# A change to a kernel

A Trainium2 kernel in Tile for eight cores. Each change is traced through the code before it is run; then its result is given, and at the end why.

## The inputs

From the reference program:

~~~python
kernel_name = 'mk_seq_postln_d1_jaxref_r8_20e676'
_drawn_inputs = setup_float32
def setup_float32(seed: int=0):
    np.random.seed(seed)
    _w = jnp.asarray
    def _L0_attn_setup():
        import jax, jax.numpy as jnp
        import numpy as np
        N_HEAD = 32
        ROPE_BASE = 10000.0
        def _rope_cos_sin(T, n_elem, dtype):
            theta = 1.0 / ROPE_BASE ** (jnp.arange(0, n_elem, 2, dtype=dtype) / n_elem)
            seq_idx = jnp.arange(T, dtype=dtype)
            idx_theta = jnp.outer(seq_idx, theta)
            idx_theta2 = jnp.concatenate([idx_theta, idx_theta], axis=-1)
            return (jnp.cos(idx_theta2), jnp.sin(idx_theta2))
        def _apply_rope(x, cos, sin):
            d2 = x.shape[-1] // 2
            rot = jnp.concatenate([-x[..., d2:], x[..., :d2]], axis=-1)
            return x * cos + rot * sin
        key = jax.random.key(0)
        k1, k2, k3, k4 = jax.random.split(key, 4)
        B, T, C = (1, 256, 512)
        s_in = 1.0 / np.sqrt(C)
        return {'x': jax.random.normal(k1, (B, T, C), jnp.float32), 'w_attn': jax.random.normal(k2, (3 * C, C), jnp.float32) * s_in, 'w_proj': jax.random.normal(k3, (C, C), jnp.float32) * s_in, 'adapter_wte': jax.random.normal(k4, (10, C), jnp.float32), 'gating': jnp.ones((1,), jnp.float32)}
    _L0_attn_in = _L0_attn_setup()
    def _L0_ffn_setup():
        import jax, jax.numpy as jnp
        import numpy as np
        TOP_K = 2
        SCALING = 32.0 / 64.0
        key = jax.random.key(0)
        ks = jax.random.split(key, 6)
        Bsz, S, Din, Dout, R, E = (4, 256, 512, 512, 64, 16)
        x = jax.random.normal(ks[0], (Bsz, S, Din), dtype=jnp.float32)
        base_w = jax.random.normal(ks[1], (Dout, Din), dtype=jnp.float32) * 0.02
        base_b = jax.random.normal(ks[2], (Dout,), dtype=jnp.float32) * 0.02
        A = jax.random.normal(ks[3], (R, Din), dtype=jnp.float32) * (1.0 / np.sqrt(Din))
        B = jax.random.normal(ks[4], (E, Dout, R), dtype=jnp.float32) * 0.02
        router_w = jax.random.normal(ks[5], (E, Din), dtype=jnp.float32) * 0.02
        return {'x': x, 'base_w': base_w, 'base_b': base_b, 'A': A, 'B': B, 'router_w': router_w}
    _L0_ffn_in = _L0_ffn_setup()
    _d = {'L0_attn_x': _L0_attn_in['x'], 'L0_attn_w_attn': _L0_attn_in['w_attn'], 'L0_attn_w_proj': _L0_attn_in['w_proj'], 'L0_attn_adapter_wte': _L0_attn_in['adapter_wte'], 'L0_attn_gating': _L0_attn_in['gating'], 'L0_ffn_base_w': _L0_ffn_in['base_w'], 'L0_ffn_base_b': _L0_ffn_in['base_b'], 'L0_ffn_A': _L0_ffn_in['A'], 'L0_ffn_B': _L0_ffn_in['B'], 'L0_ffn_router_w': _L0_ffn_in['router_w']}
    _x0 = _d['L0_attn_x']
    _d['L0_attn_x'] = jax.random.normal(jax.random.fold_in(jax.random.key(0), 1), (2, 1024, 512), dtype=_x0.dtype)
    del _x0
    return _d
def setup_float32(seed=0):
    import zlib
    import numpy as np
    out = dict(_drawn_inputs(seed))
    spreads = {}
    factors = {'L0_ffn_base_b': 3.179}
    for name, (base, spread) in spreads.items():
        noise = np.random.default_rng([zlib.crc32(name.encode()), seed]).standard_normal(out[name].shape)
        drawn = base * np.exp(spread * noise) if base else spread * noise
        out[name] = jnp.asarray(drawn.astype(out[name].dtype))
    for name, factor in factors.items():
        out[name] = (out[name] * factor).astype(out[name].dtype)
    return out
def setup_inputs():
    return {k: jnp.asarray(v).astype(jnp.bfloat16) for k, v in setup_float32(0).items()}
~~~

## The kernel

This version passes the check below. Parts that the changes do not touch are left out, as marked.

~~~python
import numpy as np
import ml_dtypes
import concourse.bass as bass
from concourse import mybir
from concourse.libnrt import (
    PhysicalAddress,
    get_dma_mask_from_physical,
    logical_to_physical_core_id,
)
BF = mybir.dt.bfloat16
F32 = mybir.dt.float32
I32 = mybir.dt.int32
U32 = mybir.dt.uint32
AF = mybir.ActivationFunctionType
ALU = mybir.AluOpType
AX = mybir.AxisListType
ET = mybir.EngineType
GROUPS = [list(range(8))]
BLOCKS = [(0, 512), (512, 512)]
CHUNKS = [(0, 512, 0), (512, 384, 1), (896, 128, 1)]
LIMIT = 280.0 * 280.0
NEG = -1.0e30
WARM = 8
FILL = [(1, 2), (1, 1), (1, 1)]
def input_shard_spec():
    return {"L0_attn_x": ("core_a", None, None)}
def _np_bf(a):
    return np.ascontiguousarray(a).astype(ml_dtypes.bfloat16)
def _constants():
    eye = np.eye(128, dtype=np.float32)
    rot = np.zeros((128, 256), np.float32)
# ... lines 32 to 63 left out
    amask = np.zeros((128, 4), np.float32)
# ... lines 65 to 87 left out
    f[:, 3] = ((np.arange(128) % 32) == 17).astype(np.float32)
    f[:, 4:20] = np.arange(16)[None, :]
    f[:, 20] = f[:, 3] * NEG
    return _np_bf(early), _np_bf(late), _np_bf(tab), f
def kernel(tc, ins, outs):
    nc = tc.nc
    with tc.sbuf_pool(name="sb", bufs=1) as pool, tc.sbuf_pool(name="rot", bufs=2) as rot, tc.psum_pool(
        name="ps", bufs=1
    ) as pp:
        with tc.manual_schedule(engines={ET.PE, ET.Activation, ET.DVE, ET.Pool, ET.SP}):
            _body(tc, nc, ins, outs, pool, rot, pp)
class Fill:
    def __init__(self):
        self.q = []
        self.held = False
    def add(self, *gens):
        self.q.extend(gens)
    def step(self, n=1):
        while n > 0 and self.q:
            g = self.q[0]
            try:
                v = next(g)
                n -= 1
            except StopIteration:
                self.q.pop(0)
                continue
            if v == "r" and len(self.q) > 1:
                self.q[0], self.q[1] = self.q[1], self.q[0]
    def drain(self):
        while self.q:
            self.step()
def _body(tc, nc, ins, outs, pool, rot, pp):
    PE, ACT, DVE, PO, SP = nc.tensor, nc.scalar, nc.vector, nc.gpsimd, nc.sync
    c_early, c_late, c_tab, c_f = _constants()
    NE, NL = c_early.shape[1], c_late.shape[1]
# ... lines 123 to 126 left out
    d_mbig = nc.inline_tensor(
        _np_bf(np.where(np.arange(896)[None, :] - 384 > np.arange(128)[:, None], NEG, 0.0)), name="c_mbig"
    )
    x = ins["L0_attn_x"]
    w = ins["L0_attn_w_attn"]
    NC = len(CHUNKS)
    cst = pool.tile([128, NE], BF, name="cst")
    cl = pool.tile([128, NL], BF, name="cl")
    tab = pool.tile([128, 1024], BF, name="tab")
    mbig = pool.tile([128, 896], BF, name="mbig")
    cf = pool.tile([128, 21], F32, name="cf")
    xt = pool.tile([128, 8, 512], BF, name="xt")
    wn = pool.tile([128, 3, 512], BF, name="wn")
    wte = pool.tile([10, 512], BF, name="wte")
    gat = pool.tile([128, 1], BF, name="gat")
    xres = pool.tile([128, NC, 512], BF, name="xres")
    w2n = pool.tile([128, 4, 128], BF, name="w2n")
    bn = pool.tile([128, 4, 2, 64], BF, name="bn")
    arn = pool.tile([128, 512], BF, name="arn")
    rtn = pool.tile([16, 512], BF, name="rtn")
    biasb = pool.tile([128, 512], BF, name="biasb")
# ... lines 148 to 176 left out
    for ci, (c0, cn, _) in enumerate(CHUNKS):
        T = cn // 4
# ... lines 179 to 188 left out
    amask = cl[:, o : o + 4]; o += 4
# ... lines 190 to 194 left out
    eps = cf[:, 0:1]
    mcol = cf[:, 1:2]
    ocol = cf[:, 2:3]
    hcol = cf[:, 3:4]
    hbig = cf[:, 20:21]
    iota16 = cf[:, 4:20]
    warm = pool.tile([128, 1], F32, name="warm")
    wz = pool.tile([128, 512], BF, name="wz")
# ... lines 203 to 205 left out
    xT = pool.tile([128, 4, 1024], BF, name="xT")
    wqT = pool.tile([128, 4, 256], BF, name="wqT")
    wkT = pool.tile([128, 4, 256], BF, name="wkT")
    wvT = pool.tile([128, 4, 128], BF, name="wvT")
    qa = [pool.tile([128, 1024], BF, name=f"qa{g}") for g in range(2)]
    ka = [pool.tile([128, 1024], BF, name=f"ka{g}") for g in range(2)]
    kd = [pool.tile([128, 1024], BF, name=f"kd{g}") for g in range(2)]
    odiag = [pool.tile([128, 1024], BF, name=f"odiag{g}") for g in range(2)]
    for g in range(2):
        PO.memset(odiag[g][:], 0.0)
    vaug = pool.tile([128, 8, 8, 32], BF, name="vaug")
    PO.memset(vaug[:, :, :, 16:32], 1.0)
    nmax = pool.tile([128, 1], F32, name="nmax")
    PO.memset(nmax[:], 0.0)
    acol = pool.tile([128, 1], F32, name="acol")
    PO.memset(acol[:], 1.0)
    combp = pool.tile([128, 128], BF, name="combp")
    PO.memset(combp[:], 0.0)
    SP.dma_start(out=mbig[:], in_=d_mbig[:, :])
    SP.dma_start(out=biasb[:], in_=ins["L0_ffn_base_b"][:].partition_broadcast(128))
    wteT = pool.tile([128, 4, 8, 10], BF, name="wteT")
    akb = [pool.tile([128, 4, 10], BF, name=f"akb{g}") for g in range(2)]
    avb = pool.tile([80, 128], BF, name="avb")
    oa = pool.tile([128, 1024], BF, name="oa")
    wsh = pool.tile([128, 1024], BF, name="wsh")
    wall = pool.tile([128, 8, 1024], BF, name="wall")
    AT = pool.tile([128, 4, 128], BF, name="AT")
    RT = pool.tile([128, 4, 16], BF, name="RT")
    gbuf = [pool.tile([128, 8, 512], BF, name=f"gbuf{c}") for c in range(NC)]
    ysend = [pool.tile([128, 8, cn // 4], BF, name=f"ysend{c}") for c, (_, cn, _) in enumerate(CHUNKS)]
    yrecv = [pool.tile([128, 8, cn // 4], BF, name=f"yrecv{c}") for c, (_, cn, _) in enumerate(CHUNKS)]
    for gb in gbuf:
        PO.memset(gb[:], 0.0)
    wpT = lambda i: wall[:, i, 0:512]
    bwT = lambda i: wall[:, 4 + i, 0:512]
    BT = lambda p: wall[:, p, 512:1024]
    obank = pp.tile([128, 512], F32, name="obank")
    def mt(dtype=F32):
        return pp.tile([128, 512 if dtype == F32 else 1024], dtype, name="m", tag="m", bufs=1)
    def st(dtype=F32):
        return pp.tile([128, 1024 if dtype == F32 else 2048], dtype, name="s", tag="s", bufs=3)
    def warmup(n):
        t = mt()
        for _ in range(n):
            PE.matmul(t[:], lhsT=wz[:, 0:128], rhs=wz[:], start=True, stop=True)
    def prep_w():
        for s, dst in ((1, wkT), (0, wqT)):
            t = st()
            for kt in range(4):
                PE.matmul(t[:, kt * 256 : kt * 256 + 256], lhsT=wn[:, s, kt * 128 : kt * 128 + 128],
                          rhs=rotm, start=True, stop=True)
            DVE.tensor_copy(dst[:, 0:2, :].rearrange("p a b -> p (a b)"), t[:, 0:512])
            ACT.copy(dst[:, 2:4, :].rearrange("p a b -> p (a b)"), t[:, 512:1024])
    def prep_wv(al):
        t = al(BF)
        for kt in range(4):
            PE.transpose(t[:, kt * 128 : kt * 128 + 128], wn[:, 2, kt * 128 : kt * 128 + 128], ident)
        DVE.tensor_copy(wvT[:].rearrange("p a b -> p (a b)"), t[:, 0:512])
    def xtrans(bi, al, act):
        c0, cn = BLOCKS[bi]
        t0 = c0 // 128
        for half in range(2):
            t = al(BF)
            tt = t[:, 0:1024].rearrange("p (k i c) -> p k i c", k=4, i=2)
            for i in range(2):
                for kt in range(4):
                    PE.transpose(tt[:, kt, i, :], xt[:, t0 + 2 * half + i, kt * 128 : kt * 128 + 128], ident)
            dst = xT[:, :, c0 + 256 * half : c0 + 256 * half + 256]
            src = tt.rearrange("p k i c -> p k (i c)")
            if act == 2:
                ACT.copy(dst, src)
            elif act:
                ACT.copy(dst[:, 2:4], src[:, 2:4])
                DVE.tensor_copy(dst[:, 0:2], src[:, 0:2])
            else:
                DVE.tensor_copy(dst, src)
            yield
    flags = {}
    def proj_qk(bi, al, first):
        c0, cn = BLOCKS[bi]
        sq = [rot.tile([128, 512], BF, name=f"sq{i}") for i in range(4)]
        kc = [rot.tile([128, 512], BF, name=f"kc{g}") for g in range(2)]
        def raw(wT, dst, off, g, s):
            t = al()
            for kt in range(4):
                PE.matmul(t[:, 0:cn], lhsT=wT[:, kt, g * 128 : g * 128 + 128],
                          rhs=xT[:, kt, c0 : c0 + cn], start=kt == 0, stop=kt == 3)
                if kt == 1 and not first:
                    yield
            if first:
                ACT.activation(s[:, 0:cn], t[:, 0:cn], AF.Square)
            DVE.tensor_tensor(out=dst[:, off : off + cn], in0=t[:, 0:cn], in1=tab[:, c0 : c0 + cn], op=ALU.mult)
            yield
        def fold(g):
            t = al()
            PE.matmul(t[:, 0:cn], lhsT=dupsum, rhs=kc[g][:, 0:cn], start=True, stop=True)
            if first:
                ACT.copy(ka[g][:, c0 : c0 + cn], t[:, 0:cn])
                DVE.tensor_copy(kd[g][:, c0 : c0 + cn], t[:, 0:cn])
            else:
                DVE.tensor_copy(ka[g][:, c0 : c0 + cn], t[:, 0:cn])
                PO.tensor_copy(kd[g][:, c0 : c0 + cn], ka[g][:, c0 : c0 + cn])
                PO.tensor_tensor(out=sq[2 + g][:, 0:cn], in0=kc[g][:, 0:cn], in1=kc[g][:, 0:cn], op=ALU.mult)
                PO.tensor_tensor(out=sq[g][:, 0:cn], in0=qa[g][:, c0 : c0 + cn], in1=qa[g][:, c0 : c0 + cn], op=ALU.mult)
            yield
        for g in range(2):
            yield from raw(wkT, kc[g], 0, g, sq[2 + g])
        if first:
            yield from fold(0)
        yield from raw(wqT, qa[0], c0, 0, sq[0])
        if first:
            yield from fold(1)
        yield from raw(wqT, qa[1], c0, 1, sq[1])
        if not first:
            for g in range(2):
                yield from fold(g)
        if first:
            oq, ok = ones_k, ones_k
        else:
            oq, ok = ones_q, ones_q
        return sq, oq, ok
    def vproj(bi, al, act=False):
        c0, cn = BLOCKS[bi]
        t0, nt = c0 // 128, cn // 128
        t = al()
        for i in range(nt):
            for kt in range(4):
                PE.matmul(t[:, i * 128 : i * 128 + 128], lhsT=xT[:, kt, c0 + i * 128 : c0 + i * 128 + 128],
                          rhs=wvT[:, kt, :], start=kt == 0, stop=kt == 3)
            if i == 1:
                yield "h"
        (ACT.copy if act else DVE.tensor_copy)(vaug[:, t0 : t0 + nt, :, 0:16], t[:, 0:cn].rearrange("p (t h d) -> p t h d", t=nt, h=8))
        yield
    def bound(bi, al, sqs):
        sq, oq, ok = sqs
        c0, cn = BLOCKS[bi]
        DVE.memset(nmax[0:64, :], 0.0)
        t = al()
        for i in range(4):
            PE.matmul(t[32 * i : 32 * i + 32, 0:cn], lhsT=oq if i < 2 else ok, rhs=sq[i][:, 0:cn], start=True, stop=True)
        mx = rot.tile([128, 1], F32, name="mx")
        DVE.tensor_reduce(out=mx[:], in_=t[:, 0:cn], axis=AX.X, op=ALU.max)
        nb = rot.tile([128, 1], BF, name="nb")
        DVE.tensor_tensor(out=nb[:], in0=nmax[:], in1=mx[:], op=ALU.max)
        DVE.tensor_copy(nmax[:], nb[:])
        yield
        t = al(BF)
        PE.transpose(t[0:1, 0:128], nb[:], ident)
        m2 = rot.tile([1, 2], F32, name="m2")
        DVE.tensor_reduce(out=m2[:], in_=t[0:1, 0:128].rearrange("p (a b) -> p a b", a=2), axis=AX.X, op=ALU.max)
        flag = rot.tile([1, 1], I32, name="flag")
        DVE.tensor_scalar(out=flag[:], in0=m2[:, 0:1], scalar1=m2[:, 1:2], scalar2=LIMIT, op0=ALU.mult, op1=ALU.is_gt)
        if bi:
            DVE.tensor_tensor(out=flag[:], in0=flag[:], in1=flags[bi - 1][:], op=ALU.max)
        flags[bi] = flag
        yield
    def adapter_prep():
        t = mt(BF)
        for kt in range(4):
            PE.transpose(t[:, kt * 10 : kt * 10 + 10], wte[:, kt * 128 : kt * 128 + 128], ident[0:10, 0:10])
        DVE.tensor_copy(wteT[:], t[:, 0:40].rearrange("p (k a) -> p k a", k=4).unsqueeze(2).to_broadcast([128, 4, 8, 10]))
        gatf = pool.tile([128, 1], F32, name="gatf")
        DVE.tensor_copy(gatf[:], gat[:])
        yield
        t = mt()
        for g in range(2):
            for kt in range(4):
                PE.matmul(t[:, g * 10 : g * 10 + 10], lhsT=wkT[:, kt, g * 128 : g * 128 + 128],
                          rhs=wteT[:, kt, 0, :], start=kt == 0, stop=kt == 3)
        akt = pool.tile([128, 20], BF, name="akt")
        DVE.tensor_copy(akt[:], t[:, 0:20])
        yield
        t = mt()
        for kt in range(4):
            PE.matmul(t[0:80, 0:128], lhsT=wteT[:, kt, :, :].rearrange("p a b -> p (a b)"), rhs=wvT[:, kt, :],
                      start=kt == 0, stop=kt == 3)
        DVE.scalar_tensor_tensor(out=avb[:], in0=t[0:80, 0:128], scalar=gatf[0:80, :], in1=vmask[0:80, :],
                                 op0=ALU.mult, op1=ALU.mult)
        yield
        t = mt()
        PE.matmul(t[:, 0:20], lhsT=duptop, rhs=akt[:], start=True, stop=True)
        for g in range(2):
            DVE.scalar_tensor_tensor(out=akb[g][:], in0=t[:, g * 10 : g * 10 + 10].unsqueeze(1).to_broadcast([128, 4, 10]),
                                     scalar=acol[:], in1=amask.unsqueeze(2).to_broadcast([128, 4, 10]),
                                     op0=ALU.mult, op1=ALU.mult)
        yield
    def adapter_block(bi):
        c0, cn = BLOCKS[bi]
        t0, nt = c0 // 128, cn // 128
        t = mt()
        pa = rot.tile([128, 4, 8, 10], F32, name="pa")
        mx = rot.tile([128, 4, 8], F32, name="amx")
        for i in range(nt):
            for g in range(2):
                PE.matmul(t[:, i * 80 + g * 40 : i * 80 + g * 40 + 40],
                          lhsT=qa[g][:, c0 + i * 128 : c0 + i * 128 + 128],
                          rhs=akb[g][:].rearrange("p a b -> p (a b)"), start=True, stop=True)
        v = t[:, 0 : nt * 80].rearrange("p (t h k) -> p t h k", t=nt, h=8)
        DVE.tensor_reduce(out=mx[:, 0:nt], in_=v, axis=AX.X, op=ALU.max)
        DVE.tensor_tensor(out=pa[:, 0:nt], in0=v, in1=mx[:, 0:nt].unsqueeze(3).to_broadcast([128, nt, 8, 10]), op=ALU.subtract)
        yield
        pe_ = rot.tile([128, 4, 8, 10], BF, name="pe_")
        ACT.activation(pe_[:, 0:nt].rearrange("p t h k -> p (t h k)"), pa[:, 0:nt].rearrange("p t h k -> p (t h k)"),
                       AF.Exp, scale=1.0 / float(np.sqrt(512.0)))
        yield
        sm = rot.tile([128, 4, 8], F32, name="asm")
        DVE.tensor_reduce(out=sm[:, 0:nt], in_=pe_[:, 0:nt], axis=AX.X, op=ALU.add)
        DVE.reciprocal(sm[:, 0:nt], sm[:, 0:nt])
        pn = rot.tile([128, 4, 8, 10], BF, name="pn")
        DVE.tensor_tensor(out=pn[:, 0:nt], in0=pe_[:, 0:nt], in1=sm[:, 0:nt].unsqueeze(3).to_broadcast([128, nt, 8, 10]), op=ALU.mult)
        yield
        t = mt(BF)
        for i in range(nt):
            PE.transpose(t[0:80, i * 128 : i * 128 + 128], pn[:, i].rearrange("p h k -> p (h k)"), ident)
        paT = rot.tile([80, 512], BF, name="paT")
        DVE.tensor_copy(paT[:, 0:cn], t[0:80, 0:cn])
        yield
        t = mt()
        PE.matmul(t[:, 0:cn], lhsT=avb[:], rhs=paT[:, 0:cn], start=True, stop=True)
        DVE.tensor_copy(oa[:, c0 : c0 + cn], t[:, 0:cn])
        yield
    def wprep():
        t = mt(BF)
        for ot in range(4):
            PE.transpose(t[:, ot * 128 : ot * 128 + 128], w2n[:, ot, :], ident)
            PE.transpose(t[:, 512 + ot * 128 : 512 + ot * 128 + 128], bn[:, ot].rearrange("p e r -> p (e r)"), ident)
        DVE.tensor_copy(wsh[:], t[:])
        with tc.collective(replica_groups=GROUPS, shared_outs=[wall[:]], sems=1, alternate_barrier_sems=True) as cc:
            (r,) = cc.sems
            inc = cc.remote_dma_broadcast_einops(wall[:], wsh[:], remote_sem=r, repeat="R p f -> S p R f")
            cc.wait_inc(r, inc, acquire=[wall[:]])
        yield
        t = mt(BF)
        for it in range(4):
            PE.transpose(t[:, it * 128 : it * 128 + 128], arn[:, it * 128 : it * 128 + 128], ident)
        for it in range(4):
            PE.transpose(t[:, 512 + it * 16 : 512 + it * 16 + 16], rtn[:, it * 128 : it * 128 + 128], ident[0:16, 0:16])
        DVE.tensor_copy(AT[:].rearrange("p a b -> p (a b)"), t[:, 0:512])
        DVE.tensor_copy(RT[:].rearrange("p a b -> p (a b)"), t[:, 512:576])
        yield
    def guard(bi):
        c0, cn = BLOCKS[bi]
        t0, nt = c0 // 128, cn // 128
        rv = nc.values_load(flags[bi][0:1, 0:1], skip_runtime_bounds_check_because="the flag is 0 or 1")
        with tc.If(rv > 0):
            DVE.tensor_copy(acol[:], mcol)
            for g in range(2):
                t = st()
                PE.matmul(t[:, 0:cn], lhsT=sumonly, rhs=qa[g][:, c0 : c0 + cn], start=True, stop=True)
                DVE.tensor_scalar(out=qa[g][:, c0 : c0 + cn], in0=t[:, 0:cn], scalar1=hcol, scalar2=None, op0=ALU.add)
                DVE.tensor_scalar(out=ka[g][:, 0 : c0 + cn], in0=ka[g][:, 0 : c0 + cn], scalar1=mcol, scalar2=ocol,
                                  op0=ALU.mult, op1=ALU.add)
                DVE.tensor_scalar(out=kd[g][:, c0 : c0 + cn], in0=kd[g][:, c0 : c0 + cn], scalar1=0.0, scalar2=hbig,
                                  op0=ALU.mult, op1=ALU.add)
            with tc.For_i(0, nt, 1) as i:
                off = i * 128 + c0
                qi = rot.tile([128, 2, 128], BF, name="g_qi", bufs=1)
                ki = rot.tile([128, 2, 128], BF, name="g_ki", bufs=1)
                qh = rot.tile([128, 2, 4, 128], BF, name="g_qh", bufs=1)
                vi = rot.tile([128, 8, 32], BF, name="g_vi", bufs=1)
                mi = rot.tile([128, 512], BF, name="g_mi", bufs=1)
                mp = rot.tile([128, 2, 4, 32], BF, name="g_mp", bufs=1)
                mq = rot.tile([128, 1], F32, name="g_mq", bufs=1)
                am = amask.unsqueeze(2).to_broadcast([128, 4, 128])
                for g in range(2):
                    DVE.tensor_copy(qi[:, g, :], qa[g][:, bass.ds(off, 128)])
                    DVE.tensor_copy(ki[:, g, :], ka[g][:, bass.ds(off, 128)])
                    DVE.tensor_tensor(out=qh[:, g], in0=qi[:, g, :].unsqueeze(1).to_broadcast([128, 4, 128]), in1=am, op=ALU.mult)
                DVE.tensor_copy(vi[:], vaug[:, bass.ds(i + t0, 1), :, :].rearrange("p a h d -> p (a h) d"))
                DVE.tensor_copy(mi[:], mbig[:, bass.ds(384 - i * 128, 512)])
# ... lines 476 to 486 left out
                for g in range(2):
# ... lines 488 to 497 left out
                    pd = rot.tile([128, 4, 128], BF, name="g_pd", bufs=1)
                    ACT.activation(pd[:].rearrange("p a b -> p (a b)"), t[:, 0:512], AF.Exp, scale=0.25)
                    t = st()
                    for j in range(4):
                        PE.matmul(t[:, j * 128 : j * 128 + 128], lhsT=vi[:, 4 * g : 4 * g + 4, :].rearrange("p a b -> p (a b)"),
                                  rhs=pd[:, j, :], start=True, stop=True)
                    for j in range(4):
                        DVE.tensor_copy(odiag[g][32 * j : 32 * j + 32, bass.ds(off, 128)],
                                        t[32 * j : 32 * j + 32, j * 128 : j * 128 + 128])
    def units(ci):
        c0, cn, _ = CHUNKS[ci]
        t0, nt = c0 // 128, cn // 128
        segs = [(kt, 0, cn) for kt in range(t0)] + [(t0 + i, i * 128, cn - i * 128) for i in range(nt)]
        out, cur, used = [], [], 0
        for kt, q0, n in segs:
            while n:
                diag = kt >= t0 and q0 == (kt - t0) * 128
                m = min(128 if diag else n, 512 - used)
                cur.append((kt, q0, m, used, diag))
                q0, n, used = q0 + m, n - m, used + m
                if used == 512:
                    out.append((512, cur))
                    cur, used = [], 0
        if cur:
            out.append((used, cur))
        return out
    osb = {}
    pend = []
    def s_unit(ci, g, b):
        c0 = CHUNKS[ci][0]
        S = [st(), st()]
        nseg = len(b[1])
        for i, (kt, q0, n, col, diag) in enumerate(b[1]):
            lk = kd if diag else ka
            for hh in range(2):
                for pr in range(2):
                    j = 2 * pr + hh
                    PE.matmul(S[pr][:, hh * 512 + col : hh * 512 + col + n],
                              lhsT=lk[g][32 * j : 32 * j + 32, kt * 128 : kt * 128 + 128],
                              rhs=qa[g][32 * j : 32 * j + 32, c0 + q0 : c0 + q0 + n],
                              start=i == 0, stop=i == nseg - 1, tile_position=(32 * j, 0))
        P = [rot.tile([128, 2, 512], BF, name=f"P{pr}", bufs=4) for pr in range(2)]
        for pr in range(2):
            ACT.activation(P[pr][:, :, 0 : b[0]], S[pr][:].rearrange("p (a b) -> p a b", a=2)[:, :, 0 : b[0]],
                           AF.Exp, scale=0.25)
            for kt, q0, n, col, diag in b[1]:
                if diag:
                    v = P[pr][:, :, col : col + 128]
                    PO.affine_select(out=v, in_=v, pattern=[[0, 2], [1, 128]], base=0, channel_multiplier=-1,
                                     compare_op=ALU.is_ge, fill=0.0)
        return P
    def pv_unit(ci, g, b, P, first, last):
        cn = CHUNKS[ci][1]
        ns = len(b[1])
        for si, (kt, q0, n, col, diag) in enumerate(b[1]):
            for j in range(4):
                PE.matmul(obank[32 * j : 32 * j + 32, q0 : q0 + n], lhsT=vaug[:, kt, 4 * g + j, :],
                          rhs=P[j // 2][:, j % 2, col : col + n], start=first and si == 0, stop=last and si == ns - 1,
                          tile_position=(0, 32 * j))
        if last:
            ob = rot.tile([128, 512], BF, name=f"ob{g}")
            c0 = CHUNKS[ci][0]
            DVE.tensor_tensor(out=ob[:, 0:cn], in0=obank[:, 0:cn], in1=odiag[g][:, c0 : c0 + cn], op=ALU.add)
            osb[ci, g] = ob
    def attention(ci, fill, na, nb, flush=False):
        bl = units(ci)
        for g in range(2):
            for bi, b in enumerate(bl):
                P = s_unit(ci, g, b)
                while len(pend) > 1:
                    pv_unit(*pend.pop(0))
                    if pend[0][4]:
                        break
                fill(na)
                pend.append((ci, g, b, P, bi == 0, bi == len(bl) - 1))
                fill(nb)
        if flush:
            while pend:
                pv_unit(*pend.pop(0))
    def normalize(ci, al):
        c0, cn, _ = CHUNKS[ci]
        T = cn // 4
        nt = cn // 128
        tl = al()
        for i in range(nt):
            for g in range(2):
                PE.matmul(tl[:, i * 8 : i * 8 + 8], lhsT=osb[ci, g][:, i * 128 : i * 128 + 128], rhs=lsel[g],
                          start=g == 0, stop=g == 1)
        rl = rot.tile([128, 4, 8], F32, name="rl")
        DVE.reciprocal(rl[:, 0:nt].rearrange("p a b -> p (a b)"), tl[:, 0 : nt * 8])
        rx = rot.tile([128, 4, 8, 16], BF, name="rx")
        DVE.tensor_copy(rx[:, 0:nt], rl[:, 0:nt].unsqueeze(3).to_broadcast([128, nt, 8, 16]))
        yield
        tv = al()
        for g in range(2):
            PE.matmul(tv[:, 0:cn], lhsT=selv[g], rhs=osb[ci, g][:, 0:cn], start=g == 0, stop=g == 1)
        yv = rot.tile([128, 512], BF, name="yv")
        (ACT.copy if ci == NC - 1 else DVE.tensor_copy)(yv[:, 0:cn], tv[:, 0:cn])
        yield
        tr = al()
        for i in range(nt):
            PE.matmul(tr[:, i * 128 : i * 128 + 128], lhsT=rx[:, i].rearrange("p a b -> p (a b)"), rhs=ident,
                      start=True, stop=True)
        DVE.tensor_tensor(out=yv[:, 0:cn], in0=tr[:, 0:cn], in1=yv[:, 0:cn], op=ALU.mult)
        for half in range(2):
            DVE.tensor_tensor(out=ysend[ci][:, 4 * half : 4 * half + 4, :].rearrange("p a b -> p (a b)"),
                              in0=yv[:, 0:cn], in1=oa[:, c0 : c0 + cn], op=ALU.add)
        with tc.collective(replica_groups=GROUPS, shared_outs=[yrecv[ci][:]], sems=1, alternate_barrier_sems=True) as cc:
            (r,) = cc.sems
            inc = cc.remote_dma_broadcast_einops(yrecv[ci][:], ysend[ci][:].rearrange("p a b -> p (a b)"), remote_sem=r,
                                                 rearrange="R p (S t) -> S p R t")
            cc.wait_inc(r, inc, acquire=[yrecv[ci][:]])
        for _ in range(4 if ci < NC - 1 else 1):
            yield
    def layernorm(t, T, out, pre):
        st_ = rot.tile([128, 1, 6], F32, name=pre + "st")
        DVE.bn_stats(out=st_[:T, 0, :], in_=t)
        mv = rot.tile([128, 2], F32, name=pre + "mv")
        DVE.bn_aggr(out=mv[:T], in_=st_[:T])
        rs = rot.tile([128, 1], F32, name=pre + "rs")
        ACT.activation(rs[:T], mv[:T, 1:2], AF.Ln, bias=eps[:T])
        ACT.activation(rs[:T], rs[:T], AF.Exp, scale=-0.5)
        DVE.tensor_scalar(out=out, in0=t, scalar1=mv[:T, 0:1], scalar2=rs[:T], op0=ALU.subtract, op1=ALU.mult)
    def tail(ci, al):
        c0, cn, _ = CHUNKS[ci]
        T = cn // 4
        ys = rot.tile([128, 4, 128], BF, name="ys")
        bsel = (pid_s // 4) * 4
        DVE.tensor_copy(ys[:, :, 0:T], yrecv[ci][:, bass.ds(bsel, 4), :])
        t = al()
        PE.matmul(t[:T, 0:512], lhsT=ident[0:T, 0:T], rhs=xres[:T, ci, :], start=True, stop=False)
        for i in range(4):
            PE.matmul(t[:T, 0:512], lhsT=ys[:, i, 0:T], rhs=wpT(i), start=False, stop=i == 3)
            if i == 1:
                yield
        x1 = rot.tile([128, 512], BF, name="x1")
        layernorm(t[:T, 0:512], T, x1[:T], "a")
        yield
        yield
        t = al(BF)
        for i in range(4):
            PE.transpose(t[:, i * T : i * T + T], x1[:T, i * 128 : i * 128 + 128], ident[0:T, 0:T])
        x1T = rot.tile([128, 4, 128], BF, name="x1T")
        DVE.tensor_copy(x1T[:, :, 0:T], t[:, 0 : 4 * T].rearrange("p (a b) -> p a b", a=4))
        yield
        t = al()
        for i in range(4):
            PE.matmul(t[:T, 0:16], lhsT=x1T[:, i, 0:T], rhs=RT[:, i, :], start=i == 0, stop=i == 3)
        for i in range(4):
            PE.matmul(t[:, 128 : 128 + T], lhsT=AT[:, i, :], rhs=x1T[:, i, 0:T], start=i == 0, stop=i == 3)
        lo = rot.tile([128, 16], F32, name="lo")
        DVE.tensor_copy(lo[:T], t[:T, 0:16])
        m8 = rot.tile([128, 8], F32, name="m8")
        DVE.max(out=m8[:T], in_=lo[:T])
        nm = rot.tile([128, 1], F32, name="nm")
        DVE.tensor_scalar(out=nm[:T], in0=m8[:T, 0:1], scalar1=-1.0, scalar2=None, op0=ALU.mult)
        ex = rot.tile([128, 16], F32, name="ex")
        zz = rot.tile([128, 1], F32, name="zz")
        ACT.activation(ex[:T], lo[:T], AF.Exp, bias=nm[:T], accum_out=zz[:T])
        h2 = rot.tile([128, 128], BF, name="h2")
        DVE.tensor_copy(h2[:, 0:T], t[:, 128 : 128 + T])
        i8 = rot.tile([128, 8], U32, name="i8")
        DVE.max_index(out=i8[:T], in_max=m8[:T], in_values=lo[:T])
        i2 = rot.tile([128, 2], F32, name="i2")
        DVE.tensor_copy(i2[:T], i8[:T, 0:2])
        mk = rot.tile([128, 16], F32, name="mk")
        DVE.tensor_scalar(out=mk[:T], in0=iota16[:T], scalar1=i2[:T, 0:1], scalar2=None, op0=ALU.is_equal)
        DVE.scalar_tensor_tensor(out=mk[:T], in0=iota16[:T], scalar=i2[:T, 1:2], in1=mk[:T], op0=ALU.is_equal, op1=ALU.add)
        s12 = rot.tile([128, 1], F32, name="s12")
        DVE.scalar_tensor_tensor(out=ex[:T], in0=ex[:T], scalar=1.0, in1=mk[:T], op0=ALU.mult, op1=ALU.mult,
                                 accum_out=s12[:T])
        DVE.tensor_scalar(out=zz[:T], in0=zz[:T], scalar1=1e-6, scalar2=s12[:T], op0=ALU.mult, op1=ALU.add)
        DVE.reciprocal(zz[:T], zz[:T])
        DVE.tensor_scalar(out=combp[:T, 0:16], in0=ex[:T], scalar1=zz[:T], scalar2=0.5, op0=ALU.mult, op1=ALU.mult)
        x1b = rot.tile([128, 512], BF, name="x1b")
        PO.tensor_tensor(out=x1b[:T], in0=x1[:T], in1=biasb[:T], op=ALU.add)
        mm = [(x1T[:, i, 0:T], bwT(i)) for i in range(4)] + [(ident[0:T, 0:T], x1b[:T, :])]
        tz = None
        if ci == NC - 1:
            tz = al()
            for i, (l, r) in enumerate(mm):
                PE.matmul(tz[:T, 0:512], lhsT=l, rhs=r, start=i == 0, stop=False)
            mm = []
        yield
        yield
        yield
        t = al(BF)
        PE.transpose(t[:, 0:T], combp[:T, :], ident[0:T, 0:T])
        cT = rot.tile([128, 128], BF, name="cT")
        DVE.tensor_copy(cT[:, 0:T], t[:, 0:T])
        yield
        ut = rot.tile([128, 8, 128], BF, name="ut")
        npt = min(8, 512 // T)
        for p0 in range(0, 8, npt):
            n = min(npt, 8 - p0)
            t = al()
            for p in range(n):
                PE.matmul(t[:, p * T : p * T + T], lhsT=rep[p0 + p], rhs=cT[:, 0:T], start=True, stop=True)
            DVE.tensor_tensor(out=ut[:, p0 : p0 + n, 0:T], in0=t[:, 0 : n * T].rearrange("p (a b) -> p a b", a=n),
                              in1=h2[:, 0:T].unsqueeze(1).to_broadcast([128, n, T]), op=ALU.mult)
            yield
        t = al() if tz is None else tz
        mm += [(ut[:, p, 0:T], BT(p)) for p in range(8)]
        for i, (l, r) in enumerate(mm):
            PE.matmul(t[:T, 0:512], lhsT=l, rhs=r, start=tz is None and i == 0, stop=i == len(mm) - 1)
            if i % 2 and i < len(mm) - 1:
                yield
        x2 = rot.tile([128, 512], BF, name="x2")
        layernorm(t[:T, 0:512], T, x2[:T], "b")
        gb = gbuf[ci]
        with tc.collective(replica_groups=GROUPS, shared_outs=[gb[:]], sems=1, alternate_barrier_sems=True) as cc:
            (r,) = cc.sems
            for arm in tc.SwitchCoreId([ET.Pool], n=128):
# ... lines 711 to 714 left out
                pa = PhysicalAddress.from_phys(tgt, node_id=arm.node_id_4)
                cc.remote_dma(gb[:T, rank, :], x2[:T, :], remote_sem=r, pid=pa.pnc, routing_id=pa.rid,
                              dma_engine_mask=get_dma_mask_from_physical(me, tgt))
                if rank == 0:
# ... lines 719 to 728 left out
        yield
    def run(gen):
        while True:
            try:
                next(gen)
            except StopIteration as e:
                return e.value
    def idle(n):
        for _ in range(n):
            yield
    fa, fb = Fill(), Fill()
    warmup(WARM)
    run(xtrans(0, st, 1))
    prep_w()
    sqs = run(proj_qk(0, st, True))
    b0 = bound(0, st, sqs)
    next(b0)
    prep_wv(mt)
    xg = xtrans(1, st, 2)
    next(xg)
    run(b0)
    run(xg)
    run(vproj(0, st, True))
    guard(0)
    def block1():
        sqs = yield from proj_qk(1, st, False)
        yield from bound(1, st, sqs)
        yield from vproj(1, st)
    fa.add(block1())
    fb.add(wprep(), adapter_prep(), adapter_block(0))
    attention(0, lambda n: (fa.step(n), fb.step(1)), *FILL[0])
    fa.drain()
    fb.drain()
    guard(1)
    def ready(ci):
        while (ci, 1) not in osb:
            yield
    fb.add(ready(0), normalize(0, mt), adapter_block(1), tail(0, mt), ready(1), normalize(1, mt))
    attention(1, fb.step, *FILL[1])
    attention(2, fb.step, *FILL[2], flush=True)
    fb.drain()
    run(normalize(2, st))
    run(tail(1, st))
    run(tail(2, st))
~~~

## The check

Each version is built for the chip and then run in the instruction-level simulator with its race detector on. The run must end, and the outputs must be finite and agree with the reference within bounds. A version can fail by a data race, a semaphore race, a deadlock, NaN or inf, wrong values, a read of memory that it has not written, or a refusal by the build. The simulator fills memory that was never written with NaN and refuses most reads of bytes that still belong to an earlier tile. Tile gives a tile its slot at its first write; tiles of one tag take their slots in the order in which the code first writes them, while other ready work may be reordered; a deadlock over slots is found when the kernel is built. The race detector takes semaphore waits and drains, with what follows from them, as order. Queue order serves between TensorE's matmuls and transposes, except in the row-tile case below; on another engine it does not order a compute instruction's write after an earlier compute instruction's read, whatever the distance. It also counts as data races, when nothing orders them, two engines on one PSUM bank and 32-partition quadrant, reads included; two matmuls from different row tiles of one tiling mode into one bank and quadrant; and two Pool instructions in which different Q7 cores both read or both write the same 16 partitions, the cores being counted from each operand's start partition. A wait on an engine's compute instruction covers its earlier compute instructions. Most reads of SBUF or PSUM bytes last written under another tensor's name are refused, padding included.

## Change 1, to the kernel above

~~~diff
--- before.py
+++ after.py
@@ -99,20 +99,19 @@
 class Fill:
     def __init__(self):
         self.q = []
-        self.held = False
+        self.kind = None
     def add(self, *gens):
         self.q.extend(gens)
-    def step(self, n=1):
-        while n > 0 and self.q:
-            g = self.q[0]
+    def step(self, act=True):
+        while self.q:
+            if self.kind and "A" in self.kind and not act:
+                return
             try:
-                v = next(g)
-                n -= 1
+                self.kind = next(self.q[0])
+                return
             except StopIteration:
                 self.q.pop(0)
-                continue
-            if v == "r" and len(self.q) > 1:
-                self.q[0], self.q[1] = self.q[1], self.q[0]
+                self.kind = None
     def drain(self):
         while self.q:
             self.step()
@@ -217,14 +216,15 @@
     PO.memset(vaug[:, :, :, 16:32], 1.0)
     nmax = pool.tile([128, 1], F32, name="nmax")
     PO.memset(nmax[:], 0.0)
-    acol = pool.tile([128, 1], F32, name="acol")
-    PO.memset(acol[:], 1.0)
+    acol = [pool.tile([128, 1], F32, name=f"acol{b}") for b in range(2)]
+    for b in range(2):
+        PO.memset(acol[b][:], 1.0)
     combp = pool.tile([128, 128], BF, name="combp")
     PO.memset(combp[:], 0.0)
     SP.dma_start(out=mbig[:], in_=d_mbig[:, :])
     SP.dma_start(out=biasb[:], in_=ins["L0_ffn_base_b"][:].partition_broadcast(128))
     wteT = pool.tile([128, 4, 8, 10], BF, name="wteT")
-    akb = [pool.tile([128, 4, 10], BF, name=f"akb{g}") for g in range(2)]
+    akb = [[pool.tile([128, 4, 10], BF, name=f"akb{b}{g}") for g in range(2)] for b in range(2)]
     avb = pool.tile([80, 128], BF, name="avb")
     oa = pool.tile([128, 1024], BF, name="oa")
     wsh = pool.tile([128, 1024], BF, name="wsh")
@@ -295,6 +295,8 @@
             if first:
                 ACT.activation(s[:, 0:cn], t[:, 0:cn], AF.Square)
             DVE.tensor_tensor(out=dst[:, off : off + cn], in0=t[:, 0:cn], in1=tab[:, c0 : c0 + cn], op=ALU.mult)
+            if not first:
+                DVE.tensor_tensor(out=s[:, 0:cn], in0=dst[:, off : off + cn], in1=dst[:, off : off + cn], op=ALU.mult)
             yield
         def fold(g):
             t = al()
@@ -305,8 +307,6 @@
             else:
                 DVE.tensor_copy(ka[g][:, c0 : c0 + cn], t[:, 0:cn])
                 PO.tensor_copy(kd[g][:, c0 : c0 + cn], ka[g][:, c0 : c0 + cn])
-                PO.tensor_tensor(out=sq[2 + g][:, 0:cn], in0=kc[g][:, 0:cn], in1=kc[g][:, 0:cn], op=ALU.mult)
-                PO.tensor_tensor(out=sq[g][:, 0:cn], in0=qa[g][:, c0 : c0 + cn], in1=qa[g][:, c0 : c0 + cn], op=ALU.mult)
             yield
         for g in range(2):
             yield from raw(wkT, kc[g], 0, g, sq[2 + g])
@@ -384,9 +384,9 @@
         yield
         t = mt()
         PE.matmul(t[:, 0:20], lhsT=duptop, rhs=akt[:], start=True, stop=True)
-        for g in range(2):
-            DVE.scalar_tensor_tensor(out=akb[g][:], in0=t[:, g * 10 : g * 10 + 10].unsqueeze(1).to_broadcast([128, 4, 10]),
-                                     scalar=acol[:], in1=amask.unsqueeze(2).to_broadcast([128, 4, 10]),
+        for b, g in ((0, 0), (0, 1), (1, 0), (1, 1)):
+            DVE.scalar_tensor_tensor(out=akb[b][g][:], in0=t[:, g * 10 : g * 10 + 10].unsqueeze(1).to_broadcast([128, 4, 10]),
+                                     scalar=acol[b][:], in1=amask.unsqueeze(2).to_broadcast([128, 4, 10]),
                                      op0=ALU.mult, op1=ALU.mult)
         yield
     def adapter_block(bi):
@@ -399,11 +399,11 @@
             for g in range(2):
                 PE.matmul(t[:, i * 80 + g * 40 : i * 80 + g * 40 + 40],
                           lhsT=qa[g][:, c0 + i * 128 : c0 + i * 128 + 128],
-                          rhs=akb[g][:].rearrange("p a b -> p (a b)"), start=True, stop=True)
+                          rhs=akb[bi][g][:].rearrange("p a b -> p (a b)"), start=True, stop=True)
         v = t[:, 0 : nt * 80].rearrange("p (t h k) -> p t h k", t=nt, h=8)
         DVE.tensor_reduce(out=mx[:, 0:nt], in_=v, axis=AX.X, op=ALU.max)
         DVE.tensor_tensor(out=pa[:, 0:nt], in0=v, in1=mx[:, 0:nt].unsqueeze(3).to_broadcast([128, nt, 8, 10]), op=ALU.subtract)
-        yield
+        yield "A"
         pe_ = rot.tile([128, 4, 8, 10], BF, name="pe_")
         ACT.activation(pe_[:, 0:nt].rearrange("p t h k -> p (t h k)"), pa[:, 0:nt].rearrange("p t h k -> p (t h k)"),
                        AF.Exp, scale=1.0 / float(np.sqrt(512.0)))
@@ -448,7 +448,7 @@
         t0, nt = c0 // 128, cn // 128
         rv = nc.values_load(flags[bi][0:1, 0:1], skip_runtime_bounds_check_because="the flag is 0 or 1")
         with tc.If(rv > 0):
-            DVE.tensor_copy(acol[:], mcol)
+            DVE.tensor_copy(acol[bi][:], mcol)
             for g in range(2):
                 t = st()
                 PE.matmul(t[:, 0:cn], lhsT=sumonly, rhs=qa[g][:, c0 : c0 + cn], start=True, stop=True)
@@ -536,6 +536,8 @@
                               lhsT=lk[g][32 * j : 32 * j + 32, kt * 128 : kt * 128 + 128],
                               rhs=qa[g][32 * j : 32 * j + 32, c0 + q0 : c0 + q0 + n],
                               start=i == 0, stop=i == nseg - 1, tile_position=(32 * j, 0))
+        return S
+    def exp_unit(S, b):
         P = [rot.tile([128, 2, 512], BF, name=f"P{pr}", bufs=4) for pr in range(2)]
         for pr in range(2):
             ACT.activation(P[pr][:, :, 0 : b[0]], S[pr][:].rearrange("p (a b) -> p a b", a=2)[:, :, 0 : b[0]],
@@ -559,18 +561,19 @@
             c0 = CHUNKS[ci][0]
             DVE.tensor_tensor(out=ob[:, 0:cn], in0=obank[:, 0:cn], in1=odiag[g][:, c0 : c0 + cn], op=ALU.add)
             osb[ci, g] = ob
-    def attention(ci, fill, na, nb, flush=False):
+    def attention(ci, fill, flush=False):
         bl = units(ci)
         for g in range(2):
             for bi, b in enumerate(bl):
-                P = s_unit(ci, g, b)
-                while len(pend) > 1:
+                S = s_unit(ci, g, b)
+                fill(True)
+                P = exp_unit(S, b)
+                while len(pend) > 0:
                     pv_unit(*pend.pop(0))
-                    if pend[0][4]:
+                    if pend and pend[0][4]:
                         break
-                fill(na)
                 pend.append((ci, g, b, P, bi == 0, bi == len(bl) - 1))
-                fill(nb)
+                fill(False)
         if flush:
             while pend:
                 pv_unit(*pend.pop(0))
@@ -614,9 +617,11 @@
         DVE.bn_stats(out=st_[:T, 0, :], in_=t)
         mv = rot.tile([128, 2], F32, name=pre + "mv")
         DVE.bn_aggr(out=mv[:T], in_=st_[:T])
+        yield "AH"
         rs = rot.tile([128, 1], F32, name=pre + "rs")
         ACT.activation(rs[:T], mv[:T, 1:2], AF.Ln, bias=eps[:T])
         ACT.activation(rs[:T], rs[:T], AF.Exp, scale=-0.5)
+        yield "H"
         DVE.tensor_scalar(out=out, in0=t, scalar1=mv[:T, 0:1], scalar2=rs[:T], op0=ALU.subtract, op1=ALU.mult)
     def tail(ci, al):
         c0, cn, _ = CHUNKS[ci]
@@ -629,10 +634,11 @@
         for i in range(4):
             PE.matmul(t[:T, 0:512], lhsT=ys[:, i, 0:T], rhs=wpT(i), start=False, stop=i == 3)
             if i == 1:
-                yield
+                yield "H"
         x1 = rot.tile([128, 512], BF, name="x1")
-        layernorm(t[:T, 0:512], T, x1[:T], "a")
-        yield
+        yield from layernorm(t[:T, 0:512], T, x1[:T], "a")
+        x1b = rot.tile([128, 512], BF, name="x1b")
+        PO.tensor_tensor(out=x1b[:T], in0=x1[:T], in1=biasb[:T], op=ALU.add)
         yield
         t = al(BF)
         for i in range(4):
@@ -651,11 +657,16 @@
         DVE.max(out=m8[:T], in_=lo[:T])
         nm = rot.tile([128, 1], F32, name="nm")
         DVE.tensor_scalar(out=nm[:T], in0=m8[:T, 0:1], scalar1=-1.0, scalar2=None, op0=ALU.mult)
+        if al is mt:
+            h2 = rot.tile([128, 128], BF, name="h2")
+            DVE.tensor_copy(h2[:, 0:T], t[:, 128 : 128 + T])
+        yield "A"
         ex = rot.tile([128, 16], F32, name="ex")
         zz = rot.tile([128, 1], F32, name="zz")
         ACT.activation(ex[:T], lo[:T], AF.Exp, bias=nm[:T], accum_out=zz[:T])
-        h2 = rot.tile([128, 128], BF, name="h2")
-        DVE.tensor_copy(h2[:, 0:T], t[:, 128 : 128 + T])
+        if al is not mt:
+            h2 = rot.tile([128, 128], BF, name="h2")
+            DVE.tensor_copy(h2[:, 0:T], t[:, 128 : 128 + T])
         i8 = rot.tile([128, 8], U32, name="i8")
         DVE.max_index(out=i8[:T], in_max=m8[:T], in_values=lo[:T])
         i2 = rot.tile([128, 2], F32, name="i2")
@@ -669,8 +680,6 @@
         DVE.tensor_scalar(out=zz[:T], in0=zz[:T], scalar1=1e-6, scalar2=s12[:T], op0=ALU.mult, op1=ALU.add)
         DVE.reciprocal(zz[:T], zz[:T])
         DVE.tensor_scalar(out=combp[:T, 0:16], in0=ex[:T], scalar1=zz[:T], scalar2=0.5, op0=ALU.mult, op1=ALU.mult)
-        x1b = rot.tile([128, 512], BF, name="x1b")
-        PO.tensor_tensor(out=x1b[:T], in0=x1[:T], in1=biasb[:T], op=ALU.add)
         mm = [(x1T[:, i, 0:T], bwT(i)) for i in range(4)] + [(ident[0:T, 0:T], x1b[:T, :])]
         tz = None
         if ci == NC - 1:
@@ -678,7 +687,6 @@
             for i, (l, r) in enumerate(mm):
                 PE.matmul(tz[:T, 0:512], lhsT=l, rhs=r, start=i == 0, stop=False)
             mm = []
-        yield
         yield
         yield
         t = al(BF)
@@ -701,9 +709,9 @@
         for i, (l, r) in enumerate(mm):
             PE.matmul(t[:T, 0:512], lhsT=l, rhs=r, start=tz is None and i == 0, stop=i == len(mm) - 1)
             if i % 2 and i < len(mm) - 1:
-                yield
+                yield "H"
         x2 = rot.tile([128, 512], BF, name="x2")
-        layernorm(t[:T, 0:512], T, x2[:T], "b")
+        yield from layernorm(t[:T, 0:512], T, x2[:T], "b")
         gb = gbuf[ci]
         with tc.collective(replica_groups=GROUPS, shared_outs=[gb[:]], sems=1, alternate_barrier_sems=True) as cc:
             (r,) = cc.sems
@@ -754,19 +762,33 @@
         sqs = yield from proj_qk(1, st, False)
         yield from bound(1, st, sqs)
         yield from vproj(1, st)
+    def both(act):
+        if not (fb.kind and "H" in fb.kind):
+            fa.step(act)
+        if not (fa.kind and "H" in fa.kind):
+            fb.step(act)
+    def chunk0(act):
+        fa.step(act)
+        fa.step(act)
+        fb.step(act)
+    def ready(ci):
+        while (ci, 1) not in osb:
+            yield
     fa.add(block1())
-    fb.add(wprep(), adapter_prep(), adapter_block(0))
-    attention(0, lambda n: (fa.step(n), fb.step(1)), *FILL[0])
+    fb.add(wprep())
+    attention(0, chunk0)
     fa.drain()
     fb.drain()
     guard(1)
-    def ready(ci):
-        while (ci, 1) not in osb:
-            yield
-    fb.add(ready(0), normalize(0, mt), adapter_block(1), tail(0, mt), ready(1), normalize(1, mt))
-    attention(1, fb.step, *FILL[1])
-    attention(2, fb.step, *FILL[2], flush=True)
+    fa.add(adapter_prep(), adapter_block(0), adapter_block(1))
+    fb.add(ready(0), normalize(0, mt), tail(0, mt), ready(1), normalize(1, mt), tail(1, mt))
+    attention(1, both)
+    attention(2, both, flush=True)
+    while fa.q:
+        both(True)
+    last = Fill()
+    last.add(normalize(2, st), tail(2, st))
+    while last.q:
+        last.step()
+        fb.step()
     fb.drain()
-    run(normalize(2, st))
-    run(tail(1, st))
-    run(tail(2, st))
~~~

### Trace

1. The diff, in order.
 - `Fill.step` advances one generator item per call and returns early if `kind` holds "A" and `act` is false.
 - `acol` and `akb` become per-block lists.
 - `raw` squares on DVE into `s` when not first, and `fold` loses its two Pool squares.
 - `adapter_prep` and `adapter_block` use `akb[b][g]`; one yield becomes "A". `guard` writes `acol[bi]`.
 - `s_unit` is split: it returns `S` (two `s` slots), and `exp_unit` makes `P`.
 - `attention` calls `fill(True)` between S and exp, then drains `pend` to empty, appends, and calls `fill(False)`.
 - `layernorm` becomes a generator with "AH" and "H" yields.
 - In `tail`, `x1b` and `h2` move, and some yields become "H" or "A".
 - The schedule: chunk 0 carries `block1` and `wprep` only. `adapter_prep`, `adapter_block(0)` and `adapter_block(1)` go on `fa` during chunks 1 and 2, beside `normalize` and `tail` on `fb`.

2. Is every square that `bound(1)` reads still written? For k, `raw(wkT, kc[g], 0, g, sq[2 + g])` writes `kc[g][:, 0:512]` and then `s`, which is `sq[2+g]`. For q, `dst` is `qa[g]` at offset 512, and `s` is `sq[g]`. All four `sq` are written before `bound` reads `sq[i][:, 0:cn]`. Both inputs and the output are SBUF bf16, legal on DVE. The added DVE read of `dst` follows a DVE write of it, and Tile places the wait from its access history. Closed by the added `DVE.tensor_tensor(out=s[:, 0:cn], ...)`.

3. Can tag `s` (3 slots) jam in chunk 0, now that both S tiles are held across `fill(True)`? `units(0)` covers 512+384+256+128 = 1280 columns, so units of 512, 512 and 256: three per g, six in all. During `fill(True)` S holds two slots and `block1` holds at most one unfinished `t`. A further `t` follows the DVE read of the earlier one, which needs no S. `block1` when not first has no ACT work, so the exp that frees S does not sit behind it. The PE queue meets no wait whose release comes from a later PE instruction. This place holds.

4. Does `pend` behave? In the first unit it is empty. From then on each unit pops the single entry; `if pend and pend[0][4]` guards the empty list. At the end of `attention(0)` one entry is left: chunk 0, g=1, last unit, `last` true. It is popped in the first unit of `attention(1)`, where `pv_unit` sets `osb[0, 1]`. The four P buffers per pr cover the entry held plus the new one.

5. Are `acol[b]` and `akb[b][g]` written before use? `PO.memset(acol[b][:], 1.0)` covers both b. `adapter_prep` writes all four `akb` tiles through the (b, g) list, and it comes ahead of both adapter blocks on `fa`. Both guards are traced before it. Closed for these names.

6. Who writes `oa` before `normalize` reads it? The only printed writer is `DVE.tensor_copy(oa[:, c0 : c0 + cn], t[:, 0:cn])` at the end of `adapter_block`. The reader is in `normalize`'s third segment: `in0=yv[:, 0:cn], in1=oa[:, c0 : c0 + cn]`. Before the change, `adapter_block(0)` was on the `fb` queue of chunk 0, and `fb.drain()` finished it before chunk 1. Now writer and reader sit on two separate queues, so the calls must be counted.

7. Chunk 1 has four segments of 384, then 384, 256 and 128: 2304 columns, five units per g, two fills per unit. At the start both kinds are None, because both queues have been popped empty. None of the calls below meets an "A" or "H" kind: `adapter_prep`, `ready` and `normalize` all yield bare.
 - Call 1 (True, unit 0): `fa` runs `adapter_prep` to its 1st yield (`wteT`). `fb` runs `ready(0)`, which yields since `(0, 1)` is not in `osb`. After it, `pv_unit` sets `osb[0, 1]`.
 - Call 2 (False): `fa` reaches the 2nd yield (`akt`). `fb`: `ready(0)` ends, the `while` loop pops it, and `normalize(0, mt)` runs to its 1st yield (`rl`, `rx`).
 - Call 3 (True, unit 1): `fa` reaches the 3rd yield (`avb`). `fb` reaches `normalize`'s 2nd yield (`yv`).
 - Call 4 (False): `fa` reaches the 4th yield (`akb`). `fb` runs `normalize`'s third segment, which emits the adds reading `oa[:, 0:512]`, and then the collective that sends `ysend[0]`.

8. Where is the writer at that point? `adapter_block(0)` has not started: it begins on call 5 and stops at `yield "A"`. Call 6 has `act` False, so `fa` returns there. It resumes on call 7 (exp), then calls 8 (`pn`), 9 (`paT`) and 10 (the `oa` copy). The write of `oa[:, 0:512]` is thus traced six calls after its first read. Could Tile reorder the write ahead of the read? Its dependencies come from access history in the order traced, so the later write is a write after that read, held behind it. No order delivers the data.

9. Could something else have written `oa`? `oa = pool.tile([128, 1024], BF, name="oa")` has no memset beside it, unlike `odiag` or `combp`, and it is created after the left-out setup lines. The left-out parts of `guard` and `tail` are not judged; no printed line there touches `oa`. Even a slot over bytes used earlier would hold nothing written under that name.

10. Remaining places. Tag `m` has one slot, shared by `fa` and `fb`; `tail` holds `t` across yields marked "H" or "AH", and `both` then does not step `fa`. `normalize` consumes each `m` tile inside its segment. The `h2` copy moves ahead of `yield "A"` when `al is mt`, so `t` is fully read before `fa` may take the slot. In the closing loop `last` uses `st` and `fb` uses `mt`, so they do not compete. `x1b` is written before the matmuls that read it. `normalize(1)` comes far later, after `adapter_block(1)` has had room to run, so the trouble is with chunk 0 alone.

11. Weighing. One fault is found and it is fixed by the Python order, hence present on every schedule: `normalize(0)` reads `oa[:, 0:512]` before anything has written it. NaN in `ysend` would be the consequence, but the unwritten read itself is met first. A failure as a read of unwritten memory is the forecast.

Verdict before the run: it reads memory that it has not written, or goes out of bounds (chance of passing: 4 in 100).

### Result

The version read memory that it had not written, or went out of bounds.

~~~text
concourse.bass_interp.WorkerFailure: Worker process crashed during simulation: 1 (exit code 1), 2 (exit code 1), 3 (exit code 1), 4 (exit code 1), 5 (exit code 1), 6 (exit code 1), 8 (exit code 1)
Worker 1 raised RuntimeError: Attempt to read data for sbuf tensor oa_183 (id: 46) accessed memory that's uninitialized
(The other workers' errors are in this exception's `raised`, and on stderr.)
~~~

## Trying a fix

Steps 6 to 9 already found this: worker 1's unwritten tensor `oa_183` is `oa`, whose columns 0:512 `normalize(0, mt)` reads on call 4, while `adapter_block(0)` writes them on call 10. A repair can make the reader's queue wait for its block's writer. `ready(ci)` is the place, since it already holds that queue and serves chunk 1 as well.

~~~diff
--- before.py
+++ after.py
@@ -424,4 +424,5 @@
         PE.matmul(t[:, 0:cn], lhsT=avb[:], rhs=paT[:, 0:cn], start=True, stop=True)
         DVE.tensor_copy(oa[:, c0 : c0 + cn], t[:, 0:cn])
+        osb["oa", bi] = oa
         yield
     def wprep():
@@ -773,5 +774,5 @@
         fb.step(act)
     def ready(ci):
-        while (ci, 1) not in osb:
+        while (ci, 1) not in osb or ("oa", CHUNKS[ci][2]) not in osb:
             yield
     fa.add(block1())
~~~

The block-0 copy is traced on call 10, so `normalize(0)` starts there and reads `oa` on call 12. `tail(0)` starts on call 16 and transposes `combp` on call 25 of 28, before `last` begins. In the closing loop `tail(2)` writes `combp` in iteration 10 and `tail(1)` in iteration 21, so they stay apart. Both `ob` slots are free in time. The collectives of chunk 2's `normalize` and `tail(0)` change places, which with faults hidden so far is the remaining risk. Chance of passing: 83 in 100.

The patched version passed the check.

The run confirms the cure on the simulator; the patched version was not run on a chip. "writes them on call 10" is false of the failing version: the copy comes on call 14, and on call 10 only once patched. "In the closing loop" is false for `tail(1)`: the loop has 20 iterations, nineteen for the yields of `normalize(2)` and `tail(2)` and one that empties `last`. The write of `combp` by `tail(1)` is therefore the first step of `fb.drain()`, still after `tail(2)` has transposed `combp` in iteration 12. The patch also delays `normalize(0)`'s first two segments, which do not read `oa`; by the code a wait before the third would be enough. For chunk 1 the added condition never waits, so its need is unproven.

## Why change 1 failed

The rule comes from the code and the message: bytes that a DVE add reads must be written before that read, and a write traced later cannot supply an earlier read, because dependencies follow the traced order.

Before the change one queue held both sides. Of the twelve `fb` steps in `attention(0, ...)`, the eleventh made the block-0 copy, so it came before `normalize(0)`, and `fb.drain()` found the queue empty.

A chip would be harmed too (not run): by the code, the adds would take whatever bytes `oa` held into `ysend` and on to the other cores.

The trace in hindsight. Steps 6 and 7 decided it: the split queues, then the count that puts the read ahead of any step of `adapter_block(0)`. Step 6 is false in one detail, "`fb.drain()` finished it before chunk 1": `wprep`, `adapter_prep` and `adapter_block(0)` have 2, 4 and 5 yields, so the twelve `fb` steps of chunk 0 had already finished it.

Step 8 is false at "9 (`paT`) and 10 (the `oa` copy)" and "six calls after". On call 8 `tail(0)` yields "H", so `both` skips `fa` on calls 9 to 12. `paT` comes on call 13 and the copy on call 14, ten calls after the read. The conclusion stands.

Step 10 left `normalize(1)` uncounted. In the failing version `adapter_block(1)` copies `oa` on call 20, and `normalize(1)` starts on call 29. In the patched version the copy comes on call 16, and `normalize(1)` starts in the closing loop. The result confirms the doubt over `oa`; the patched version's pass agrees with the closures on slots and squares, for the simulator.

To carry over. When a change leaves a producer generator and its consumer on different fill queues, step both queues call by call, including their skip flags, and check that the write is traced before the first read.
